# A change to a kernel

A Trainium2 kernel in raw Bass. Each change is traced through the code before it is run; then its result is given, and at the end why.

## The inputs

From the reference program:

~~~python
kernel_name = 'mk_decoder_postln_d2_seqx_r2_b5a53e'
~~~

The reference program's inputs, by name, type and shape:

~~~text
x: float32 [4, 1024, 512]
ctx_1024: float32 [4, 64, 512]
mask_Bx1xS2_if1: int32 [4, 1, 64]
L0_attn_Wq: float32 [512, 512]
L0_attn_Wk: float32 [512, 512]
L0_attn_Wv: float32 [512, 512]
L0_attn_Wo: float32 [512, 512]
L0_xattn_Wq: float32 [512, 512]
L0_xattn_bq: float32 [512]
L0_xattn_Wkv: float32 [512, 1024]
L0_xattn_bkv: float32 [1024]
L0_xattn_Wout: float32 [512, 512]
L0_xattn_bout: float32 [512]
L0_ffn_base_w: float32 [512, 512]
L0_ffn_base_b: float32 [512]
L0_ffn_lora_A: float32 [512, 8]
L0_ffn_lora_B: float32 [8, 8, 512]
L0_ffn_router_w: float32 [8, 512]
L0_ffn_router_b: float32 [8]
L1_attn_qkv_w: float32 [1536, 512]
L1_attn_qkv_b: float32 [1536]
L1_attn_proj_w: float32 [512, 512]
L1_attn_proj_b: float32 [512]
L1_ffn_w1: float32 [2048, 512]
L1_ffn_conv_w: float32 [2048, 1, 3]
L1_ffn_conv_b: float32 [2048]
L1_ffn_w2: float32 [512, 2048]
~~~

## The kernel

This version passes the check below. Parts that the changes do not touch are left out, as marked.

~~~python
from contextlib import ExitStack
import numpy as np
import concourse.bass as bass
from concourse import mybir
F32 = mybir.dt.float32
F32R = mybir.dt.float32r
BF16 = mybir.dt.bfloat16
F16 = mybir.dt.float16
F8 = mybir.dt.float8e4
I32 = mybir.dt.int32
ALU = mybir.AluOpType
ACT = mybir.ActivationFunctionType
AX = mybir.AxisListType
P = 128
B = 4
S = 1024
D = 512
H = 16
HD = D // H
C = D // P
G = P // HD
T = S // P
W = 2
WT = T // W
SK = 64
F = 2048
M = F // P
E8 = 8
# ... lines 29 to 34 left out
NEG = -1e30
ROUND = 12582912.0
OFFSET = 1536.0
SCALE = float(HD) ** -0.5
LORA_SCALE = 2.0
STAGE_A, STAGE_B, STAGE_C, STAGE_D, STAGE_E, STAGE_F = range(6)
# ... lines 41 to 44 left out
PROB_SLOTS = 8
# ... lines 46 to 51 left out
    ATTENDS += [(5 * _g, 0), (5 * _g, 1), (5 * _g + 1, 0), (5 * _g + 2, 0), (5 * _g + 2, 1), (5 * _g + 3, 0), (5 * _g + 3, 1), (5 * _g + 4, 0)]
def attend_name(i, k):
# ... lines 54 to 59 stand in the diff
        self.names, self.taken = [], 0
    def claim(self, pe, name):
        n = len(self.names)
        self.names.append(name)
        if n >= len(self.banks):
            pe.wait_ge(self.freed, n - len(self.banks) + 1)
        return self.banks[n % len(self.banks)]
    def take(self, eng, name):
        n = self.taken
        assert self.names[n] == name, (n, self.names[n], name)
        self.taken += 1
        eng.wait_ge(self.filled, n + 1)
        return self.banks[n % len(self.banks)]
    def peek(self, eng, name):
        n = self.names.index(name)
        eng.wait_ge(self.filled, n + 1)
        return self.banks[n % len(self.banks)]
    def count(self, name):
        return self.names.index(name) + 1
def schedule():
    steps = [("weight", 2), ("weight", 3), ("a_key", 0), ("a_query", 0), ("a_query", 1)]
    steps += [("a_value", t) for t in range(WT)]
    for i in range(len(GROUPS) + 2):
# ... lines 83 to 98 left out
        if i == 12:
            steps.append(("weight", 4))
        if i == 18:
# ... lines 102 to 112 stand in the diff
              ("c_out", 1), ("weight", 12)]
    steps += [("transpose", 3, t) for t in range(WT)] + [("d_project", 0)]
    steps += [("transpose", 3, t) for t in range(WT, T)] + [("bias", 3, 0), ("bias", 3, 1), ("d_project", 1)]
# ... lines 116 to 125 left out
    at = {}
    for s in range(NSUB):
        last = s == NSUB - 1
# ... lines 129 to 133 left out
        for offset, step in later:
            at.setdefault(M * (s + 1) + offset, []).append(step)
    for n, step in ((1, ("e_turn", 1)), (1, ("e_out", 1, 0)), (3, ("e_out", 1, 1)), (5, ("f_round", 1)), (7, ("f_turn", 1))):
# ... lines 137 to 145 left out
def load_ahead(sp, x, dram, sb, done):
    dst = sb["mixed"][:].rearrange("p w c n -> p (w c) n")
    for h in range(2):
        sp.dma_start(dst[:, WT * h:WT * h + WT, :], x.rearrange("(h t p) n -> h p t n", p=P, h=2)[h]).then_inc(done, 16)
    for i in range(AHEAD):
        sp.dma_start(sb["weights"][:, i], weight_rows(dram, i)).then_inc(done, 16)
def prologue(nc, ctx, dram, sb, banks):
    def sem(name):
        return ctx.enter_context(nc.semaphore(name))
    loaded, ahead, turned, turn_taken, summed, rows, total, unit, cast, rounded, tern, colsum, zeroed = (sem(n) for n in (
# ... lines 156 to 159 left out
    with nc.Block() as block:
        @block.sync
        def _(sp):
            for c in range(C):
                sp.dma_start(w1f[:, c, :], dram["w1"].rearrange("(c p) n -> c p n", p=P)[c]).then_inc(chunk_loaded[c], 16)
# ... lines 165 to 171 stand in the diff
            load_ahead(sp, dram["x"][0], dram, sb, ahead)
        @block.gpsimd
        def _(pool):
            nc.gpsimd.memset(sb["ones"][:], 1.0).then_inc(zeroed, 1)
            nc.gpsimd.memset(sb["half_pow"][:], -0.5).then_inc(zeroed, 1)
            nc.gpsimd.memset(sb["ones16"][:], 1.0).then_inc(zeroed, 1)
            nc.gpsimd.memset(sb["row_ones"][:], 1.0).then_inc(zeroed, 1)
            nc.gpsimd.memset(sb["off16"][:], -OFFSET / P).then_inc(zeroed, 1)
            nc.gpsimd.memset(sb["ctx_rows"][:], 0.0).then_inc(zeroed, 1)
# ... lines 181 to 188 stand in the diff
                src = w[:].rearrange("p a n -> p (a n)")
                for c in range(C):
                    act.wait_ge(chunk_loaded[i * C + c], 16)
                    if i + c:
# ... lines 193 to 206 stand in the diff
                    act.wait_ge(rounded, 2 * (i * C + c) + 2)
                    nc.scalar.activation(dst[:, c * 2048:(c + 1) * 2048], src[:, c * 2048:(c + 1) * 2048], ACT.Identity,
                                         bias=sb["minus_round"][:], saturate=False).then_inc(tern, 1)
        @block.vector
        def _(dve):
            for i, w in enumerate((w1f, w2f)):
                dve.wait_ge(summed, C * (i + 1))
                nc.vector.tensor_reduce(sb["abs_row"][:, i:i + 1], sb["abs_sum"][:, C * i:C * i + C],
                                        AX.X, ALU.add).then_inc(rows, 1)
# ... lines 216 to 220 left out
                nc.vector.reciprocal(inv, mean).then_inc(unit, 1)
                dve.wait_ge(unit, 2 * i + 2)
                src = w[:].rearrange("p a n -> p (a n)")
                for c in range(C):
                    n = C * i + c
                    part = src[:, c * 2048:(c + 1) * 2048]
                    nc.vector.tensor_scalar(part, part, inv, ROUND, ALU.mult, ALU.add).then_inc(rounded, 1)
                    dve.wait_ge(rounded, 2 * n + 1)
                    nc.vector.tensor_scalar(part, part, ROUND - 1.0, ROUND + 1.0, ALU.max, ALU.min).then_inc(rounded, 1)
            nc.vector.tensor_scalar(sb["unit127"][:], sb["unit"][:], 1.0 / 127.0, None, ALU.mult).then_inc(unit, 1)
            dve.wait_ge(colsum, 1)
# ... lines 232 to 243 stand in the diff
                    pe.wait_ge(turn_taken, t - 5)
                for c in range(C):
                    last = nc.tensor.transpose(banks[2 + t % 6][:, P * c:P * c + P],
# ... lines 247 to 253 left out
def sequence(nc, b, dram, sb, banks, sems):
    steps = schedule()
    q = sems
    act_ring = Ring(nc, banks[0:3], q["act_ring_filled"], q["act_ring_freed"])
    dve_ring = Ring(nc, banks[3:6], q["dve_ring_filled"], q["dve_ring_freed"])
# ... lines 259 to 265 stand in the diff
    mask_q = sb["masks"][:]
    weights = {name: sb["weights"][:, i % SLOTS] for i, name in enumerate(WEIGHTS)}
    last_use = {"a_k": ("a_key", C - 1), "a_v": ("a_value", WT - 1), "a_q": ("a_query", W * C - 1),
# ... lines 269 to 276 left out
    def taken(eng, name):
        ring = ring_of(name)
        eng.wait_ge(ring.freed, ring.count(name))
    def written(eng, name):
        ring = ring_of(name)
        eng.wait_ge(ring.filled, ring.count(name))
# ... lines 283 to 293 left out
    def a_turned(eng, i, j):
        if i >= TURN_SLOTS // G:
            eng.wait_ge(q["attended"], attends_until(i - TURN_SLOTS // G))
# ... lines 297 to 300 left out
    def normed(eng, stage, tiles):
        done, before = counter("x_normed", stage)
        eng.wait_ge(done, before + tiles)
    def heads(c):
        return slice(c * P, (c + 1) * P)
    def tokens(w):
        return slice(w * D, (w + 1) * D)
    def half_tiles(h):
        return range(WT // 2 * h, WT // 2 * (h + 1))
    def half_window(w, h):
        return [WT * w + t for t in half_tiles(h)]
    def scale_hidden(engine, eng, s, i):
        taken(eng, ("f_scale", s))
        y = sb["f_y"][:, s % 2, 2 * i:2 * i + 2, :]
# ... lines 315 to 326 stand in the diff
            mm = nc.tensor.matmul
            def project(bank, weight, g, rhs, n):
                for c in range(C):
                    last = mm(bank[:, 0:n], weights[weight][:, c, heads(g)], rhs(c), start=(c == 0), stop=(c == C - 1))
                return last
# ... lines 332 to 335 left out
            def out_rows(stage, w, weight, tiles=range(WT)):
                weight_ready(pe, weight)
                for t in tiles:
                    bank = dve_ring.claim(pe, (f"{'abcdef'[stage]}_out", w * WT + t))
                    rows(bank, lambda c: sb["mixed"][:, w, c, heads(t)], weight).then_inc(dve_ring.filled, 1)
# ... lines 341 to 345 left out
            for step in steps:
                kind, *arg = step
                if kind == "transpose":
                    stage, t = arg
# ... lines 350 to 407 left out
                elif kind == "a_attend":
# ... lines 409 to 420 left out
                    last.then_inc(q["attended"], 1)
# ... lines 422 to 428 left out
                elif kind == "a_out":
                    w, h = arg
                    pe.wait_ge(q["mixed_ready"], W * (C - 1) + w + 1)
                    out_rows(STAGE_A, w, "a_o", half_tiles(h))
                elif kind == "b_context":
                    weight_ready(pe, "b_k")
                    pe.wait_ge(q["ctx_loaded"], 48)
                    for g in range(C):
                        project(act_ring.claim(pe, ("b_key", g)), "b_k", g, lambda c: sb["ctxT"][:, c, 0:SK], SK)\
                            .then_inc(act_ring.filled, 1)
                    weight_ready(pe, "b_v")
# ... lines 440 to 507 stand in the diff
                        pe.wait_ge(q["c_loaded"], 16 * 5)
                    xT_ready(pe, 2, WT * w + WT - 1)
# ... lines 510 to 686 left out
        def _(act):
            run, copy = nc.scalar.activation, nc.scalar.copy
# ... lines 689 to 695 left out
            for step in steps:
                kind, *arg = step
                if kind == "transpose":
                    stage, t = arg
# ... lines 700 to 714 left out
                elif kind == "a_score":
                    i, = arg
                    for j in range(G):
                        slot = (G * i + j) % PROB_SLOTS
# ... lines 719 to 721 left out
                        act.wait_ge(q["a_maxed"], G * i + j + 1)
                        for n, qc, o in GROUPS[i]:
                            keys = P * (qc + 1)
                            last = run(sb["prob"][:, slot, o:o + keys], bank[:, o:o + keys], ACT.Exp,
                                       bias=sb["neg_max"][:, n, qc, j:j + 1], accum_out=sb["a_sum"][:, n, qc, j:j + 1])
                        last.then_inc(score_ring(j).freed, 1)
                elif kind == "a_turn":
                    i, j = arg
                    if j == 3:
                        dst = a_turned(act, i, j)
                        copy(dst, turn_act_ring.take(act, step)[:, 0:dst.shape[1]]).then_inc(turn_act_ring.freed, 1)
                elif kind == "a_divide":
                    n, = arg
                    if n > 0:
# ... lines 736 to 743 stand in the diff
                        for j in range(G):
                            r = slice(HD * j, HD * j + HD)
                            last = run(sb["b_k"][r, g, SK * j:SK * j + SK], bank[r, 0:SK], ACT.Identity,
# ... lines 747 to 768 stand in the diff
                elif kind == "c_route":
                    w, = arg
                    act.wait_ge(q["c_logits_ready"], w + 1)
                    run(sb["c_e"][:], sb["c_lg"][:], ACT.Exp).then_inc(q["c_exp_ready"], 1)
                elif kind == "d_project":
# ... lines 774 to 776 left out
                    for i, name in enumerate(("d_q", "d_k")):
                        dst = (sb["d_qT"], sb["d_kT"])[i]
                        for g in range(C):
                            run(dst[:, g, tokens(w)], act_ring.take(act, (name, w, g)), ACT.Sigmoid,
                                bias=sb["d_bias"][:, C * i + g:C * i + g + 1],
                                accum_out=sb["d_sum"][:, 1 - i, w, g:g + 1]).then_inc(act_ring.freed, 1)
                elif kind == "d_turn":
# ... lines 784 to 786 left out
                    copy(xT[:, t // 2, D * (t % 2):D * (t % 2) + D], act_ring.take(act, step)).then_inc(act_ring.freed, 1)
# ... lines 788 to 819 left out
                elif kind == "f_hidden":
# ... lines 821 to 827 left out
                    run(sb["f_a"][:, i, :], g[:, 1:SUB + 1], ACT.Identity, scale=sb["conv_w"][:, m, 1:2],
                        bias=sb["conv_b"][:, m:m + 1]).then_inc(q["f_tap_done"], 1)
# ... lines 830 to 836 left out
                elif kind == "f_quant":
# ... lines 838 to 841 left out
                    run(sb["f_hq"][:, s % 2, 4 * k:4 * k + 4, :], sb["f_y"][:, s % 2, 4 * k:4 * k + 4, :], ACT.Identity,
                        bias=sb["offset_col"][:]).then_inc(q["f_hq_ready"], 1)
        @block.vector
        def _(dve):
            v = nc.vector
            done = [0]
            def link(ins):
                done[0] += 1
                ins.then_inc(q["dve_step"], 1)
                dve.wait_ge(q["dve_step"], done[0])
# ... lines 852 to 871 left out
            def layer_norm(stage, tiles, residual):
                for i, t in enumerate(tiles):
                    add_and_stats(stage, t, residual)
                    if i:
                        normalise(stage, tiles[i - 1])
                normalise(stage, tiles[-1])
            def add_rows(stage):
                def residual(t, bank):
                    if stage == STAGE_A:
                        dve.wait_ge(q[f"x_loaded{t // WT}"], 16)
                    if stage in (STAGE_B, STAGE_C, STAGE_D):
                        dve.wait_ge(q["bias_added"], (stage - 1) * T + t + 1)
                    return v.tensor_tensor(x[:, t, :], bank, x[:, t, :], ALU.add)
                return residual
            def window(w):
                return range(WT * w, WT * w + WT)
# ... lines 888 to 891 left out
            blocks = sb["blocks"][:, None, :].broadcast_to([P, C, P])
# ... lines 893 to 898 left out
            for step in steps:
# ... lines 900 to 908 left out
                elif kind == "a_turn":
                    i, j = arg
                    if j < 3:
                        dst = a_turned(dve, i, j)
                        v.tensor_copy(dst, turn_ring.take(dve, step)[:, 0:dst.shape[1]]).then_inc(turn_ring.freed, 1)
                elif kind == "a_attend":
                    n, _ = attend_name(*arg)
                    if tuple(arg) == ATTENDS[4 * n + 3]:
# ... lines 917 to 920 left out
                        v.reciprocal(sb["a_rcp"][:, n % 2, :], sb["a_sum"][:, n].rearrange("p q j -> p (q j)")).then_inc(q["a_recip"], 1)
                elif kind == "a_divide":
                    n, = arg
                    taken(dve, step)
                    dve.wait_ge(q["attended"], 4 * n + 4)
                    v.tensor_tensor(sb["mixed"][:, n % W, n // W, :], a_heads, sb["recip"][:], ALU.mult)\
                        .then_inc(q["mixed_ready"], 1)
# ... lines 928 to 937 stand in the diff
                    for i in range(2):
                        r = slice(64 * i, 64 * i + 64)
                        o = sb["b_v"][r, :, HD * i:HD * i + HD]
# ... lines 941 to 985 stand in the diff
                    lg, mid, red, mx = sb["c_lg"], sb["c_mid"], sb["c_red"], sb["c_mx"]
                    if w == 0:
# ... lines 988 to 990 left out
                    v.tensor_scalar(mid[:], bank[:, :, E8:16], LORA_SCALE, None, ALU.mult).then_inc(dve_ring.freed, 1)
# ... lines 992 to 1031 left out
                elif kind == "d_spread":
                    n, = arg
                    w, i = divmod(n, 2)
                    for g in range(C):
                        src = sb[("d_qT", "d_kT")[i]][:, g, tokens(w)]
                        dst = sb["recip"][:] if i else sb["d_qn"][:, g, tokens(w)]
# ... lines 1038 to 1081 left out
                    v.tensor_tensor(sb["mixed"][:, w, g, :], bank, sb["d_inv"][:, g, :], ALU.mult)\
# ... lines 1083 to 1131 left out
                elif kind == "f_absmax":
                    s, half = arg
# ... lines 1134 to 1168 left out
        def _(pool):
            g_ = nc.gpsimd
            def rstd(stage, tiles):
                stats, before = counter("stats_ready", stage)
                ready, _ = counter("rstd_ready", stage)
                for t in tiles:
                    n = before + t
                    pool.wait_ge(stats, n + 1)
                    g_.tensor_scalar(sb["var"][:, t:t + 1], sb["stats"][:, t, 1:2], LN_EPS, None, ALU.add).then_inc(ready, 1)
                    pool.wait_ge(ready, 2 * n + 1)
                    g_.tensor_tensor(sb["rstd"][:, t:t + 1], sb["var"][:, t:t + 1], sb["half_pow"][:], ALU.pow)\
                        .then_inc(ready, 1)
            def add_first_tap(n):
# ... lines 1182 to 1184 left out
                g_.tensor_tensor(a, a, sb["f_z"][:, n % DEPTH, :], ALU.add).then_inc(q["f_conv_done"], 1)
            for step in steps:
# ... lines 1187 to 1193 stand in the diff
                            .then_inc(q["bias_added"], 1)
                elif kind == "a_attend":
                    n, _ = attend_name(*arg)
                    if tuple(arg) == ATTENDS[4 * n + 3]:
# ... lines 1198 to 1200 left out
                        g_.tensor_copy(sb["a_spread"][:].rearrange("p (i d) -> p i d", d=HD),
                                       sb["a_rcp"][:, n % 2, :, None].broadcast_to([P, WT * G, HD])).then_inc(q["a_spread"], 1)
                elif kind == "b_load":
                    pool.wait_ge(q["attended"], 4 * W * C)
                    for name in ("b_k", "b_v", "b_mask_row"):
                        g_.memset(sb[name][:], 0.0).then_inc(q["b_zeroed"], 1)
                elif kind == "c_load":
                    normed(pool, STAGE_A, T)
                    g_.memset(sb["c_gm"][:], 0.0).then_inc(q["c_pad"], 1)
# ... lines 1210 to 1218 stand in the diff
                    pool.wait_ge(q["f_unit_ready"], w + 1)
                    for t in range(WT):
                        g_.tensor_scalar(sb["f_diag"][:, w, t, :], ident[:], sb["f_ax"][:, w, t:t + 1], None, ALU.mult)\
# ... lines 1222 to 1233 left out
                if step == ("d_out", 0, 1):
                    written(pool, ("d_kv", C - 1))
                    g_.memset(sb["e_p"][:], 0.0).then_inc(q["e_pad"], 1)
# ... lines 1237 to 1243 left out
        def _(sp):
            def load(dst, src, done):
                sp.dma_start(dst, src).then_inc(q[done], 16)
            for step in steps:
                kind, *arg = step
                if kind == "weight":
# ... lines 1250 to 1253 left out
                    if i == SLOTS - 1:
# ... lines 1255 to 1257 left out
                        for h in range(2):
                            load(sb["ctxT"][:, :, SK * h:SK * h + SK], dram["ctxT"][b].rearrange("(c p) k -> p c k", p=P),
                                 "ctx_loaded")
                        load(sb["ctx_rows"][0:SK, :], dram["ctx"][b], "ctx_loaded")
# ... lines 1262 to 1273 stand in the diff
                    load(sb["c_rl"][:, :, E8:16], dram["c_lora_a"].rearrange("(c p) n -> p c n", p=P), "c_loaded")
                    load(sb["c_lb"][0:64, :], dram["c_lora_b"], "c_loaded")
# ... lines 1276 to 1292 left out
def place(nc):
    sb = {}
    at = [nc.sbuf_base + (-nc.sbuf_base) % 32]
    size = {F32: 4, F32R: 4, I32: 4, BF16: 2, F16: 2, F8: 1}
    def put(name, shape, dtype=F32):
        n = int(np.prod(shape)) * size[dtype]
        sb[name] = nc.alloc_sbuf_tensor_at(name, [P, *shape], dtype, offset=at[0])
        at[0] += n + (-n) % 32
# ... lines 1301 to 1305 left out
    put("row_ones", [P], BF16)
    put("ones", [P])
# ... lines 1308 to 1314 stand in the diff
    for name, shape in (("abs_sum", [2 * C]), ("abs_row", [2]), ("unit", [2]), ("unit_inv", [2]), ("unit127", [2]),
                        ("half_pow", [1]), ("offset_col", [1]), ("minus_round", [1]), ("flow_eps", [2])):
        put(name, shape)
    put("x", [T, D])
# ... lines 1319 to 1330 stand in the diff
            ("d_const", [3], F32), ("d_sink_const", [C], F32), ("d_esum", [W], F32), ("d_fac", [C], F32),
            ("e_mx", [WT], F32), ("e_r", [W, WT], F32),
# ... lines 1333 to 1336 left out
    room = at[0]
# ... lines 1338 to 1341 left out
    at[0] = room + 68 * 1024
    room2 = at[0]
    put("prob", [PROB_SLOTS, D])
    put("a_spread", [D])
    end = at[0]
# ... lines 1347 to 1349 left out
    def again(start, limit, *entries):
        at[0] = start
# ... lines 1352 to 1361 stand in the diff
    again(room2, end, ("d_inv", [4, D]), ("d_sel", [C, P]), ("d_blk", [2 * C, P]), ("d_thin", [3, C, HD]))
    again(weights + AHEAD * C * D * 4, end, ("f_xqT", [C, S + 2], BF16), ("f_unit", [S + 2]), ("f_g", [DEPTH, SUB + 2]), ("f_a", [DEPTH, SUB]), ("f_z", [DEPTH, SUB]),
# ... lines 1364 to 1368 left out
SEMAPHORES = (
    "act_ring_filled", "act_ring_freed", "dve_ring_filled", "dve_ring_freed",
# ... lines 1371 to 1377 stand in the diff
def program(nc, dram):
    with ExitStack() as ctx:
        psum = ctx.enter_context(nc.psum_tensor("psum", [P, 8, D], F32))
        banks = [psum[:, i, :] for i in range(8)]
        sb = place(nc)
        prologue(nc, ctx, dram, sb, banks)
        sems = {name: ctx.enter_context(nc.semaphore(name)) for name in SEMAPHORES}
        with nc.Fori(0, B) as b:
            sequence(nc, b, dram, sb, banks, sems)
            for s in sems.values():
                nc.sync.sem_clear(s)
            nc.all_engine_barrier()
# ... lines 1390 to 1406 stand in the diff
    wkv, bkv = a["L0_xattn_Wkv"], a["L0_xattn_bkv"]
# ... lines 1408 to 1414 stand in the diff
        "b_bo": a["L0_xattn_bout"][None],
        "c_w": a["L0_ffn_base_w"].T, "c_router": a["L0_ffn_router_w"].T, "c_lora_a": a["L0_ffn_lora_A"],
# ... lines 1417 to 1425 left out
def kernel(**inputs):
# ... lines 1427 to 1430 left out
    dram = {name: nc.dram_tensor(f"in_{name}", a.shape, mybir.dt.from_np(a.dtype), kind="ExternalInput").ap()
            for name, a in arrays.items()}
    dram["out"] = nc.dram_tensor("out", (B, S, D), F32, kind="ExternalOutput").ap()
# ... lines 1434 to 1436 left out
~~~

## The check

Each version is built for the chip and then run in the instruction-level simulator with its race detector on. The run must end, and the outputs must be finite and agree with the reference within bounds. A version can fail by a data race, a semaphore race, a deadlock, NaN or inf, wrong values, a read of memory that it has not written, or a refusal by the build. The simulator fills memory that was never written with NaN and refuses most reads of bytes that still belong to an earlier tile.

## Change 1, to the kernel above

~~~diff
--- before.py
+++ after.py
@@ -54,6 +54,9 @@
     return GROUPS[i][k][:2]
 def attends_until(i):
     return max(ATTENDS.index((i, k)) for k in range(len(GROUPS[i]))) + 1
+HALVES = [(w, t, half) for w in range(W) for t in range(WT) for half in range(2)]
+HALF_LAG = 2
+HALF_SLOTS = 4
 class Ring:
     def __init__(self, nc, banks, filled, freed):
         self.banks, self.filled, self.freed = banks, filled, freed
@@ -102,11 +105,20 @@
             steps.append(("weight", 5))
     steps += [("a_out", 0, 0), ("a_divide", W * C - 1), ("a_out", 0, 1)]
     steps += [("transpose", 1, t) for t in range(WT)]
-    steps += [("weight", 6), ("b_load",), ("a_out", 1, 0), ("a_out", 1, 1), ("b_context",), ("weight", 7), ("weight", 8), ("weight", 9),
-              ("b_query", 0)]
+    steps += [("weight", 6), ("b_load",), ("a_out", 1, 0), ("a_out", 1, 1), ("b_context",), ("weight", 7), ("weight", 8), ("weight", 9)]
+    steps += [("b_query", 0, g) for g in range(C)]
     steps += [("transpose", 1, t) for t in range(WT, T)]
-    steps += [("bias", 1, 0), ("bias", 1, 1), ("b_max", 0), ("b_query", 1), ("weight", 10), ("b_shift", 0), ("b_max", 1),
-              ("b_shift", 1), ("b_attend", 0), ("b_attend", 1), ("b_out", 0), ("c_load",), ("b_out", 1), ("weight", 11)]
+    steps += [("bias", 1, 0), ("bias", 1, 1), ("weight", 10)]
+    steps += [("b_score", *u) for u in HALVES[:HALF_LAG]]
+    among = {0: [("b_query", 1, 0)], 1: [("b_query", 1, 1)], 3: [("b_query", 1, 2)], 4: [("b_query", 1, 3)], 7: [("b_recip", 0)],
+             9: [("b_values", 0, 0)], 10: [("b_values", 0, 1)], 11: [("b_values", 0, 2)], 12: [("b_values", 0, 3)],
+             14: [("b_out", 0, 0)], 15: [("b_recip", 1)]}
+    for i, u in enumerate(HALVES):
+        if i + HALF_LAG < len(HALVES):
+            steps.append(("b_score", *HALVES[i + HALF_LAG]))
+        steps += [("b_turn", *u)] + among.get(i, [])
+    steps += [("b_out", 0, 1)] + [("b_values", 1, g) for g in range(C)]
+    steps += [("c_load",), ("b_out", 1, 0), ("b_out", 1, 1), ("weight", 11)]
     steps += [("transpose", 2, t) for t in range(WT)] + [("c_route", 0)]
     steps += [("transpose", 2, t) for t in range(WT, T)]
     steps += [("bias", 2, 0), ("bias", 2, 1), ("c_gate", 0), ("c_route", 1), ("c_out", 0), ("c_gate", 1), ("d_load",),
@@ -165,7 +177,7 @@
             for c in range(C):
                 sp.dma_start(w2f[:, 4 * c:4 * c + 4, :],
                              dram["w2"].rearrange("(c m p) n -> c p m n", p=P, m=4)[c]).then_inc(chunk_loaded[C + c], 16)
-            for name, dst in (("c_ident", sb["ident"]), ("c_blocks", sb["blocks"]), ("c_pairs", sb["pair_ones"]),
+            for name, dst in (("c_ident", sb["ident"]), ("c_blocks", sb["blocks"]),
                               ("cw", sb["conv_w"]), ("cb", sb["conv_b"])):
                 sp.dma_start(dst[:], dram[name]).then_inc(loaded, 16)
             sp.dma_start(sb["mask_f"][:], dram["c_masks"]).then_inc(loaded, 16)
@@ -181,8 +193,6 @@
             nc.gpsimd.memset(sb["offset_col"][:], OFFSET).then_inc(zeroed, 1)
             nc.gpsimd.memset(sb["minus_round"][:], -ROUND).then_inc(zeroed, 1)
             nc.gpsimd.memset(sb["flow_eps"][:], FLOW_EPS).then_inc(zeroed, 1)
-            for i in range(2):
-                nc.gpsimd.memset(sb["shift_rows"][:, i, :].bitcast(F32), 0.0).then_inc(zeroed, 1)
         @block.scalar
         def _(act):
             for i, w in enumerate((w1f, w2f)):
@@ -193,14 +203,14 @@
                         act.wait_ge(summed, i * C + c)
                     nc.scalar.activation(sb["abs_scratch"][:], src[:, c * 2048:(c + 1) * 2048], ACT.Abs,
                                          accum_out=sb["abs_sum"][:, i * C + c:i * C + c + 1]).then_inc(summed, 1)
-            act.wait_ge(loaded, 16 * 6)
+            act.wait_ge(loaded, 16 * 5)
             nc.scalar.copy(sb["ident16"][:], sb["ident"][:]).then_inc(cast, 1)
             nc.scalar.copy(sb["masks"][:], sb["mask_f"][:]).then_inc(cast, 1)
             for t in range(T):
                 act.wait_ge(turned, t + 1)
                 nc.scalar.copy(sb["xT"][:, :, P * t:P * t + P], banks[2 + t % 6].rearrange("p (c n) -> p c n", c=C))\
                     .then_inc(turn_taken, 1)
-            act.wait_ge(zeroed, 11)
+            act.wait_ge(zeroed, 9)
             for i, (w, dst) in enumerate(((w1f, sb["w1"]), (w2f, sb["w2"]))):
                 src, dst = (x[:].rearrange("p a n -> p (a n)") for x in (w, dst))
                 for c in range(C):
@@ -232,12 +242,12 @@
             nc.vector.tensor_copy(sb["col_sum"][:], banks[1]).then_inc(unit, 1)
         @block.tensor
         def _(pe):
-            pe.wait_ge(zeroed, 11)
+            pe.wait_ge(zeroed, 9)
             for i in range(2):
                 pe.wait_ge(rows, i + 1)
                 nc.tensor.matmul(banks[0][:, 2 * i:2 * i + 1], sb["ones"][:], sb["abs_row"][:, i:i + 1],
                                  start=True, stop=True).then_inc(total, 1)
-            pe.wait_ge(loaded, 16 * 6)
+            pe.wait_ge(loaded, 16 * 5)
             pe.wait_ge(ahead, 16 * 4)
             for t in range(T):
                 if t >= 6:
@@ -259,7 +269,7 @@
     last_ring = Ring(nc, banks[7:8], q["last_ring_filled"], q["last_ring_freed"])
     turn_ring = Ring(nc, banks[3:5], q["turn_ring_filled"], q["turn_ring_freed"])
     turn_act_ring = Ring(nc, banks[5:6], q["turn_act_ring_filled"], q["turn_act_ring_freed"])
-    heads_out, heads_sum = banks[6], banks[7]
+    b_heads = (banks[6], banks[7])
     x, xT, ident, ones = sb["x"], sb["xT"], sb["ident"], sb["ones"]
     x_next = sb["mixed"][:].rearrange("p w c n -> p (w c) n")
     a_heads = banks[6]
@@ -315,12 +325,6 @@
         if s == NSUB - 1 and i == 0:
             eng.wait_ge(q["f_scaled"], M // 2 * s)
         engine.tensor_tensor(y, y, sb["f_s2b"][:, None, :].broadcast_to([P, 2, SUB]), ALU.mult).then_inc(q["f_scaled"], 1)
-    def b_attended(eng, n):
-        w, g = divmod(n, C)
-        if g % 2:
-            written(eng, ("b_values", w, g))
-        else:
-            eng.wait_ge(q["attended"], 4 * W * C + n // 2 + 1)
     with nc.Block() as block:
         @block.tensor
         def _(pe):
@@ -440,68 +444,49 @@
                     rows(dve_ring.claim(pe, ("b_value",)), lambda c: sb["ctxT"][:, c, :], "b_v")\
                         .then_inc(dve_ring.filled, 1)
                 elif kind == "b_query":
-                    w, = arg
+                    w, g = arg
                     weight_ready(pe, "b_q")
                     xT_ready(pe, 1, WT * w + WT - 1)
-                    for g in range(C):
-                        project(act_ring.claim(pe, ("b_query", w, g)), "b_q", g, lambda c: xT[:, c, tokens(w)], D)\
-                            .then_inc(act_ring.filled, 1)
-                elif kind == "b_max":
-                    w, = arg
+                    project(act_ring.claim(pe, step), "b_q", g, lambda c: xT[:, c, tokens(w)], D).then_inc(act_ring.filled, 1)
+                elif kind == "b_score":
+                    w, t, half = arg
                     taken(pe, ("b_query", w, C - 1))
                     pe.wait_ge(q["b_mask_ready"], 3)
-                    pe.wait_ge(q["b_sel_ready"], 1)
+                    bank = dve_ring.claim(pe, step)
+                    mm(bank, sb["row_ones"][:], sb["b_mask_row"][:], start=True, stop=False)
+                    for i in range(2):
+                        last = mm(bank[:, 256 * i:256 * i + 256], sb["b_q"][:, 2 * half + i, w * D + P * t:w * D + P * t + P],
+                                  sb["b_k"][:, 2 * half + i, :], start=False, stop=(i == 1))
+                    last.then_inc(dve_ring.filled, 1)
+                elif kind == "b_turn":
+                    i = HALVES.index(tuple(arg))
+                    pe.wait_ge(q["b_exp_ready"], i + 1)
+                    bank = act_ring.claim(pe, step)
+                    for k in range(4):
+                        last = nc.tensor.transpose(bank[:, heads(k)], sb["b_prob"][:, i % HALF_SLOTS, heads(k)], ident[:])
+                    last.then_inc(act_ring.filled, 1)
+                elif kind == "b_values":
+                    w, g = arg
+                    n = C * w + g
+                    taken(pe, ("b_value",))
+                    taken(pe, ("b_turn", w, WT - 1, 1))
+                    if n < 2:
+                        pe.wait_ge(q["mixed_ready"], W * C)
+                    else:
+                        pe.wait_ge(q["b_mixed"], n - 1)
+                    for a in range(2):
+                        last = mm(b_heads[n % 2][64 * a:64 * a + 64, :], sb["b_v"][:, 2 * g + a, :], sb["b_turned"][:, w, 2 * g + a, :],
+                                  start=True, stop=True)
+                    last.then_inc(q["b_attended"], 1)
+                    pe.wait_ge(q["b_spread_ready"], n + 1)
+                    bank = act_ring.claim(pe, step)
                     for t in range(WT):
-                        for half in range(2):
-                            bank = dve_ring.claim(pe, ("b_max", w, t, half))
-                            mm(bank, sb["row_ones"][:], sb["b_mask_row"][:], start=True, stop=False)
-                            for i in range(2):
-                                g = 2 * half + i
-                                last = mm(bank[:, 256 * i:256 * i + 256], sb["b_q"][:, g, w * D + P * t:w * D + P * t + P],
-                                          sb["b_k"][:, g, :], start=False, stop=(i == 1))
-                            last.then_inc(dve_ring.filled, 1)
-                elif kind == "b_shift":
-                    w, = arg
-                    pe.wait_ge(q["b_max_ready"], w + 1)
-                    bank = dve_ring.claim(pe, step)
-                    for t in range(WT):
-                        last = nc.tensor.transpose(bank[0:H, heads(t)], sb["b_neg_max"][:, t, :], ident[:])
-                    last.then_inc(dve_ring.filled, 1)
-                elif kind == "b_attend":
-                    w, = arg
-                    def attend_b(g):
-                        taken(pe, ("b_score", w, g, 1))
-                        if g % 2:
-                            sums, out = (dve_ring.claim(pe, (name, w, g)) for name in ("b_sums", "b_values"))
-                        else:
-                            sums, out = heads_sum, heads_out
-                            pe.wait_ge(q["mixed_ready"], W * C + (C * w + g) // 2)
-                        for a in range(2):
-                            last = mm(sums[64 * a:64 * a + 64, :], sb["pair_ones"][:], sb["b_exp"][:, (2 * g + a) % 4, :],
-                                      start=True, stop=True)
-                        if g % 2:
-                            last.then_inc(dve_ring.filled, 1)
-                        for a in range(2):
-                            last = mm(out[64 * a:64 * a + 64, :], sb["b_v"][:, 2 * g + a, :], sb["b_exp"][:, (2 * g + a) % 4, :],
-                                      start=True, stop=True)
-                        last.then_inc(dve_ring.filled if g % 2 else q["attended"], 1)
-                    taken(pe, ("b_shift", w))
-                    taken(pe, ("b_value",))
-                    for g in range(C):
-                        for a in range(2):
-                            bank = act_ring.claim(pe, ("b_score", w, g, a))
-                            mm(bank, sb["b_k"][:, g, P * a:P * a + P], sb["b_q"][:, g, tokens(w)],
-                               start=True, stop=False)
-                            mm(bank, sb["sel_b"][:, 2 * g + a, :], sb["shift_rows"][:, w, :],
-                               start=False, stop=True).then_inc(act_ring.filled, 1)
-                        if g > 0:
-                            attend_b(g - 1)
-                    attend_b(C - 1)
+                        last = nc.tensor.transpose(bank[:, heads(t)], sb["b_spread"][:, n % 2, heads(t)], ident[:])
+                    last.then_inc(act_ring.filled, 1)
                 elif kind == "b_out":
-                    w, = arg
-                    pe.wait_ge(q["mixed_ready"], W * C + C // 2 * (w + 1))
-                    taken(pe, ("b_values", w, C - 1))
-                    out_rows(STAGE_B, w, "b_o")
+                    w, h = arg
+                    pe.wait_ge(q["b_mixed"], C * (w + 1))
+                    out_rows(STAGE_B, w, "b_o", half_tiles(h))
                 elif kind == "c_route":
                     w, = arg
                     if w == 0:
@@ -736,8 +721,7 @@
                         act.wait_ge(q["mixed_ready"], n)
                     copy(sb["recip"][:], act_ring.take(act, step)).then_inc(act_ring.freed, 1)
                 elif kind == "b_context":
-                    act.wait_ge(q["b_loaded"], 16 * 7)
-                    copy(sb["sel_b"][:], sb["sel_b_f"][:]).then_inc(q["b_sel_ready"], 1)
+                    act.wait_ge(q["b_loaded"], 16 * 5)
                     act.wait_ge(q["b_zeroed"], 3)
                     for g in range(C):
                         bank = act_ring.take(act, ("b_key", g))
@@ -747,22 +731,23 @@
                                        bias=sb["b_bias"][r, C + g:C + g + 1])
                         last.then_inc(act_ring.freed, 1)
                 elif kind == "b_query":
-                    w, = arg
-                    for g in range(C):
-                        run(sb["b_q"][:, g, tokens(w)], act_ring.take(act, ("b_query", w, g)), ACT.Identity,
-                            bias=sb["b_bias"][:, g:g + 1]).then_inc(act_ring.freed, 1)
-                elif kind == "b_attend":
-                    w, = arg
-                    if w == 0:
-                        act.wait_ge(q["b_mask_ready"], 3)
-                    for g in range(C):
-                        for a in range(2):
-                            bank = act_ring.take(act, ("b_score", w, g, a))
-                            n = C * w + g
-                            if n >= 2:
-                                b_attended(act, n - 2)
-                            run(sb["b_exp"][:, (2 * g + a) % 4, :], bank, ACT.Exp, scale=SCALE,
-                                bias=sb["b_mask_col"][:]).then_inc(act_ring.freed, 1)
+                    w, g = arg
+                    run(sb["b_q"][:, g, tokens(w)], act_ring.take(act, step), ACT.Identity,
+                        bias=sb["b_bias"][:, g:g + 1]).then_inc(act_ring.freed, 1)
+                elif kind == "b_score":
+                    i = HALVES.index(tuple(arg))
+                    slot = sb["b_prob"][:, i % HALF_SLOTS, :]
+                    taken(act, step)
+                    run(slot, slot, ACT.Exp, scale=SCALE).then_inc(q["b_exp_ready"], 1)
+                elif kind == "b_turn":
+                    w, t, half = arg
+                    copy(sb["b_turned"][:, w, 4 * half:4 * half + 4, heads(t)],
+                         act_ring.take(act, step).rearrange("p (k n) -> p k n", k=4)).then_inc(act_ring.freed, 1)
+                elif kind == "b_values":
+                    n = C * arg[0] + arg[1]
+                    if n >= 2:
+                        act.wait_ge(q["b_mixed"], n - 1)
+                    copy(sb["b_recip_rows"][:, n % 2, :], act_ring.take(act, step)).then_inc(act_ring.freed, 1)
                 elif kind == "c_gate":
                     w, = arg
                     copy(sb["c_gmT"][:], act_ring.take(act, step)).then_inc(act_ring.freed, 1)
@@ -928,10 +913,10 @@
                 elif kind == "a_out":
                     layer_norm(STAGE_A, half_window(*arg), add_rows(STAGE_A))
                 elif kind == "b_context":
-                    dve.wait_ge(q["b_loaded"], 16 * 7)
+                    dve.wait_ge(q["b_loaded"], 16 * 5)
                     dve.wait_ge(q["b_zeroed"], 3)
-                    v.tensor_scalar(sb["b_mask_col"][:], sb["b_mask_col_i"][:], 0, NEG, ALU.is_equal, ALU.mult)\
-                        .then_inc(q["b_mask_ready"], 1)
+                    link(v.tensor_scalar(sb["b_seen"][:], sb["b_mask_all"][:], 0, None, ALU.not_equal))
+                    v.tensor_reduce(sb["b_any"][:], sb["b_seen"][:], AX.X, ALU.max).then_inc(q["b_mask_ready"], 1)
                     v.tensor_scalar(sb["b_mask_row"][0:1, :], sb["b_mask_row_i"][0:1, :], 0, NEG, ALU.is_equal, ALU.mult)\
                         .then_inc(q["b_mask_ready"], 1)
                     bank = dve_ring.take(dve, ("b_value",))
@@ -941,45 +926,43 @@
                         head = lambda a: a.rearrange("p (n k) -> p n k", k=2 * HD)[:, :, HD * i:HD * i + HD]
                         last = v.tensor_tensor(o, head(bank[r, :]), head(sb["b_bias_v"][r, :]), ALU.add)
                         last.then_inc(dve_ring.freed if i else q["b_mask_ready"], 1)
-                elif kind == "b_max":
-                    w, = arg
-                    for t in range(WT):
-                        for half in range(2):
-                            bank = dve_ring.take(dve, ("b_max", w, t, half))
-                            if w == 1 and t + half == 0:
-                                taken(dve, ("b_shift", 0))
-                            v.tensor_reduce(sb["b_neg_max"][:, t, 8 * half:8 * half + 8],
-                                            bank.rearrange("p (h k) -> p h k", h=8), AX.X, ALU.max, negate=True)\
-                                .then_inc(dve_ring.freed, 1)
-                    dve.wait_ge(dve_ring.freed, dve_ring.taken)
-                    v.scalar_tensor_tensor(sb["b_neg_max"][:], sb["b_neg_max"][:], -0.1 * NEG, sb["b_neg_max"][:],
-                                           ALU.is_lt, ALU.mult).then_inc(q["b_max_ready"], 1)
-                elif kind == "b_shift":
-                    w, = arg
-                    v.tensor_copy(sb["shift_rows"][0:H, w, :], dve_ring.take(dve, step)[0:H, :])\
+                elif kind == "b_score":
+                    i = HALVES.index(tuple(arg))
+                    bank = dve_ring.take(dve, step).rearrange("p (h k) -> p h k", k=SK)
+                    slot = sb["b_prob"][:, i % HALF_SLOTS, :].rearrange("p (h k) -> p h k", k=SK)
+                    if i >= 2:
+                        taken(dve, ("b_score", *HALVES[i - 2]))
+                    link(v.tensor_reduce(sb["b_max"][:, i % 2, :], bank, AX.X, ALU.max))
+                    if i >= HALF_SLOTS:
+                        written(dve, ("b_turn", *HALVES[i - HALF_SLOTS]))
+                        dve.wait_ge(q["b_summed"], i - HALF_SLOTS + 1)
+                    v.tensor_tensor(slot, bank, sb["b_max"][:, i % 2, :, None].broadcast_to([P, 8, SK]), ALU.subtract)\
                         .then_inc(dve_ring.freed, 1)
-                elif kind == "b_attend":
-                    w, = arg
-                    for g in range(C):
-                        odd = g % 2 == 1
-                        if odd:
-                            dve.wait_ge(q["mixed_ready"], W * C + (C * w + g) // 2 + 1)
-                        elif w + g > 0:
-                            dve.wait_ge(dve_ring.freed, dve_ring.count(("b_values",) + divmod(C * w + g - 1, C)))
-                        b_attended(dve, C * w + g)
-                        sums = dve_ring.take(dve, ("b_sums", w, g)) if odd else heads_sum
-                        floor = v.tensor_scalar(sb["recip"][:], sums, 1e-30, None, ALU.max)
-                        if odd:
-                            floor.then_inc(dve_ring.freed, 1)
-                            dve.wait_ge(dve_ring.freed, dve_ring.taken)
-                        else:
-                            link(floor)
-                        link(v.reciprocal(sb["recip"][:], sb["recip"][:]))
-                        out = dve_ring.take(dve, ("b_values", w, g)) if odd else heads_out
-                        v.tensor_tensor(sb["mixed"][:, w, g, :], out, sb["recip"][:], ALU.mult)\
-                            .then_inc(dve_ring.freed if odd else q["mixed_ready"], 1)
+                elif kind == "b_turn":
+                    w, t, half = arg
+                    i = HALVES.index(tuple(arg))
+                    if w == 1 and t + half == 0:
+                        dve.wait_ge(q["b_recip"], 1)
+                    dve.wait_ge(q["b_exp_ready"], i + 1)
+                    v.tensor_reduce(sb["b_sum"][:, 2 * half:2 * half + 2, t, :],
+                                    sb["b_prob"][:, i % HALF_SLOTS, :].rearrange("p (g j k) -> p g j k", g=2, j=G),
+                                    AX.X, ALU.add).then_inc(q["b_summed"], 1)
+                elif kind == "b_recip":
+                    w, = arg
+                    dve.wait_ge(q["b_summed"], 2 * WT * (w + 1))
+                    if w == 1:
+                        dve.wait_ge(q["b_spread_ready"], C)
+                    link(v.reciprocal(sb["b_rcp"][:], sb["b_sum"][:].rearrange("p c t j -> p (c t j)")))
+                    v.tensor_scalar(sb["b_rcp"][:], sb["b_rcp"][:], sb["b_any"][:], None, ALU.mult).then_inc(q["b_recip"], 1)
+                elif kind == "b_values":
+                    w, g = arg
+                    n = C * w + g
+                    taken(dve, step)
+                    dve.wait_ge(q["b_attended"], n + 1)
+                    v.tensor_tensor(sb["mixed"][:, w, g, :], b_heads[n % 2], sb["b_recip_rows"][:, n % 2, :], ALU.mult)\
+                        .then_inc(q["b_mixed"], 1)
                 elif kind == "b_out":
-                    layer_norm(STAGE_B, window(arg[0]), add_rows(STAGE_B))
+                    layer_norm(STAGE_B, half_window(*arg), add_rows(STAGE_B))
                 elif kind == "c_route":
                     w, = arg
                     bank = dve_ring.take(dve, step)[:, 0:16 * WT].rearrange("p (t k) -> p t k", t=WT)
@@ -1187,7 +1170,7 @@
                 kind, *arg = step
                 if kind == "bias":
                     stage, w = arg
-                    pool.wait_ge(q[f"{'abcd'[stage]}_loaded"], 16 * {1: 7, 2: 5, 3: 4}[stage])
+                    pool.wait_ge(q[f"{'abcd'[stage]}_loaded"], 16 * {1: 5, 2: 5, 3: 4}[stage])
                     for t in range(WT * w, WT * w + WT):
                         taken(pool, ("transpose", stage, t))
                         g_.tensor_tensor(x[:, t, :], x[:, t, :], sb[f"{'abcd'[stage]}_bias_o"][:], ALU.add)\
@@ -1210,9 +1193,19 @@
                     pool.wait_ge(q["c_pad"], 1)
                     g_.memset(sb["c_lb"][64:P, :], 0.0).then_inc(q["c_pad"], 1)
                     pool.wait_ge(q["c_pad"], 2)
-                elif kind in ("b_out", "c_out"):
-                    rstd("abc".index(kind[0]), range(WT * arg[0], WT * arg[0] + WT))
-                elif kind in ("a_out", "d_out", "e_out"):
+                elif kind == "b_recip":
+                    w, = arg
+                    pool.wait_ge(q["b_recip"], w + 1)
+                    for g in range(C):
+                        n = C * w + g
+                        if n >= 2:
+                            written(pool, ("b_values", (n - 2) // C, (n - 2) % C))
+                        g_.tensor_copy(sb["b_spread"][:, n % 2, :].rearrange("p (i d) -> p i d", d=HD),
+                                       sb["b_rcp"][:, WT * G * g:WT * G * (g + 1), None].broadcast_to([P, WT * G, HD]))\
+                            .then_inc(q["b_spread_ready"], 1)
+                elif kind == "c_out":
+                    rstd(STAGE_C, range(WT * arg[0], WT * arg[0] + WT))
+                elif kind in ("a_out", "b_out", "d_out", "e_out"):
                     rstd("abcde".index(kind[0]), half_window(*arg))
                 elif kind == "f_round":
                     w, = arg
@@ -1262,12 +1255,10 @@
                 elif kind == "b_load":
                     sp.wait_ge(q["attended"], 4 * W * C)
                     load(sb["b_bias"][:], dram["b_bias"], "b_loaded")
-                    load(sb["sel_b_f"][:], dram["c_sel_b"], "b_loaded")
                     load(sb["b_bias_v"][:], dram["b_bv"].to_broadcast([P, D]), "b_loaded")
                     load(sb["b_bias_o"][:], dram["b_bo"].to_broadcast([P, D]), "b_loaded")
                     load(sb["b_mask_row_i"][0:1, :], dram["mask_row"][b], "b_loaded")
-                    for h in range(2):
-                        load(sb["b_mask_col_i"][SK * h:SK * h + SK, :], dram["mask_col"][b], "b_loaded")
+                    load(sb["b_mask_all"][:], dram["mask_row"][b][:, 0:SK].to_broadcast([P, SK]), "b_loaded")
                 elif kind == "c_load":
                     normed(sp, STAGE_A, T)
                     load(sb["c_rl"][:, :, 0:E8], dram["c_router"].rearrange("(c p) n -> p c n", p=P), "c_loaded")
@@ -1308,7 +1299,6 @@
     put("ones16", [P], F16)
     put("off16", [P], F16)
     put("blocks", [P])
-    put("pair_ones", [64])
     put("col_sum", [D], F16)
     put("conv_w", [M, 3])
     put("conv_b", [M])
@@ -1319,12 +1309,11 @@
     put("xT", [C, S])
     put("mixed", [W, C, D])
     put("recip", [D])
-    put("shift_rows", [2, D], F32R)
     put("ctxT", [C, P])
     put("ctx_rows", [D])
     for name, shape, dtype in (
             ("neg_max", [W * C, WT, G], F32), ("a_sum", [W * C, WT, G], F32), ("a_rcp", [2, WT * G], F32), ("bn", [T, 6], F32), ("stats", [T, 2], F32), ("var", [T], F32), ("rstd", [T], F32),
-            ("b_bias", [2 * C], F32), ("b_mask_col_i", [1], I32), ("b_mask_col", [1], F32), ("b_neg_max", [WT, H], F32),
+            ("b_bias", [2 * C], F32), ("b_mask_all", [SK], I32), ("b_seen", [SK], F32), ("b_any", [1], F32), ("b_max", [2, E8], F32), ("b_sum", [C, WT, G], F32), ("b_rcp", [C * WT * G], F32),
             ("c_rl", [C, 16], F32), ("c_rb", [E8], F32), ("c_lg", [WT, E8], F32), ("c_mid", [WT, E8], F32), ("c_e", [WT, E8], F32),
             ("c_gate16", [WT, E8], BF16), ("c_red", [WT], F32), ("c_mx", [WT], F32),
             ("d_bias", [2 * C], F32), ("d_sum", [2, W, C], F32), ("d_sum2", [2, W, C], F32), ("d_tot", [C], F32),
@@ -1352,10 +1341,9 @@
         for entry in entries:
             put(*entry)
         assert at[0] <= limit, (entries[0][0], at[0] - limit)
-    again(room, room2, ("b_k", [C, G * SK]), ("b_v", [2 * C, 64]), ("b_q", [C, S]), ("b_exp", [4, D]),
-          ("b_mask_row", [D], BF16), ("b_bias_v", [D]), ("b_bias_o", [D]), ("b_mask_row_i", [D], I32),
-          ("sel_b", [2 * C, P], F32R), ("sel_b_f", [2 * C, P]))
-    assert at[0] <= room + 48 * 1024
+    again(room, room2, ("b_k", [C, G * SK]), ("b_v", [2 * C, 64]), ("b_q", [C, S]), ("b_prob", [HALF_SLOTS, D]),
+          ("b_turned", [W, 2 * C, D]), ("b_mask_row", [D], BF16), ("b_bias_v", [D]), ("b_mask_row_i", [D], I32))
+    again(room2 + 8 * 1024, end, ("b_bias_o", [D]), ("b_spread", [2, D]), ("b_recip_rows", [2, D]))
     again(room2, end, ("c_lb", [D]), ("c_gm", [WT, P]), ("c_gmT", [D]), ("c_bias_o", [D]))
     again(room, room2, ("d_kT", [C, S]), ("d_qT", [C, S]), ("d_v", [T, D]), ("d_qn", [C, S]), ("d_bias_v", [D]),
           ("d_bias_o", [D]))
@@ -1371,7 +1359,8 @@
     "ahead_loaded", "x_loaded0", "x_loaded1", "ctx_loaded", "weight_loaded0", "weight_loaded1", "weight_loaded2", "weight_loaded3",
     "b_loaded", "c_loaded", "d_loaded", "last_ring_filled", "last_ring_freed", "turn_ring_filled", "turn_ring_freed",
     "turn_act_ring_filled", "turn_act_ring_freed", "a_maxed", "a_recip", "a_spread", "attended", "mixed_ready",
-    "stats_ready", "rstd_ready", "x_normed", "stats_ready_late", "rstd_ready_late", "x_normed_late", "bias_added", "dve_step", "b_zeroed", "b_sel_ready", "b_mask_ready", "b_max_ready",
+    "stats_ready", "rstd_ready", "x_normed", "stats_ready_late", "rstd_ready_late", "x_normed_late", "bias_added", "dve_step", "b_zeroed", "b_mask_ready", "b_exp_ready", "b_summed",
+    "b_recip", "b_spread_ready", "b_attended", "b_mixed",
     "c_pad", "c_logits_ready", "c_exp_ready", "c_gated", "d_weights_ready", "d_inverse_ready", "d_logits_ready", "d_e_ready", "d_v_weighed",
     "e_pad", "e_exp_ready", "f_pad", "f_xq_ready", "f_diag_ready", "f_unit_ready", "f_tap_done", "f_tap2_done", "f_conv_done", "f_silu_done",
     "f_absmax_ready", "f_scaled", "f_hq_ready", "f_out_filled", "f_out_taken", "stored")
@@ -1390,17 +1379,12 @@
 def constants():
     ident = np.eye(P, dtype=np.float32)
     blocks = np.kron(np.eye(G), np.ones((HD, HD))).astype(np.float32)
-    pairs = np.kron(np.eye(2), np.ones((SK, HD))).astype(np.float32)
-    sel_b = np.zeros((P, 2 * C, P), np.float32)
-    for p in range(H // 2):
-        sel_b[2 * p, p, 0:SK] = 1.0
-        sel_b[2 * p + 1, p, SK:2 * SK] = 1.0
     sel_d = np.zeros((P, C, P), np.float32)
     for g in range(C):
         for j in range(G):
             sel_d[HD * g + E8 * j, g, HD * j:HD * j + HD] = 1.0
     masks = np.triu(np.full((P, P), NEG), 1).astype(np.float32)
-    return {"c_ident": ident, "c_blocks": blocks, "c_pairs": pairs, "c_sel_b": sel_b, "c_sel_d": sel_d, "c_masks": masks}
+    return {"c_ident": ident, "c_blocks": blocks, "c_sel_d": sel_d, "c_masks": masks}
 def layout(inputs):
     a = {k: np.asarray(v) for k, v in inputs.items()}
     qkv, qkv_b = a["L1_attn_qkv_w"], a["L1_attn_qkv_b"]
@@ -1408,7 +1392,7 @@
     column = lambda v: v.reshape(-1, P).T
     out = {
         "x": a["x"], "x_next": np.roll(a["x"], -1, 0), "ctx": a["ctx_1024"], "ctxT": a["ctx_1024"].transpose(0, 2, 1),
-        "mask_row": np.tile(a["mask_Bx1xS2_if1"], (1, 1, 8)), "mask_col": a["mask_Bx1xS2_if1"].transpose(0, 2, 1),
+        "mask_row": np.tile(a["mask_Bx1xS2_if1"], (1, 1, 8)),
         "a_q": a["L0_attn_Wq"].T, "a_k": a["L0_attn_Wk"].T, "a_v": a["L0_attn_Wv"].T, "a_o": a["L0_attn_Wo"].T,
         "b_q": a["L0_xattn_Wq"], "b_k": wkv[:, :D], "b_v": wkv[:, D:], "b_o": a["L0_xattn_Wout"],
         "b_bias": np.concatenate([column(a["L0_xattn_bq"]), column(bkv[:D])], 1), "b_bv": bkv[None, D:],
~~~

### Trace

1. Hunks in order.
- Adds `HALVES` (16 triples (w,t,half)), `HALF_LAG` 2, `HALF_SLOTS` 4.
- Schedule: `b_query` per g; new steps `b_score`, `b_turn`, `b_recip`, `b_values`; halved `b_out`; `c_load` moved.
- Prologue: drops the `c_pairs` load and two memsets; `loaded` 6→5, `zeroed` 11→9.
- `b_heads` (banks 6, 7) replaces `heads_out`, `heads_sum`; `b_attended` helper goes.
- PE, ACT, DVE, Pool branches of stage B rewritten over `b_prob`, `b_turned`, `b_max`, `b_sum`, `b_rcp`, `b_spread`, `b_recip_rows`, `b_any`.
- `b_loaded` 7→5; SP loads `b_mask_all`.
- Layout and semaphores changed, constants and inputs trimmed to match.

2. Counts. Memsets printed: ones, half_pow, ones16, row_ones, off16, ctx_rows, offset_col, minus_round, flow_eps: 9. Loads: ident, blocks, conv_w, conv_b, mask_f: 5. `b_loaded`: bias, bias_v, bias_o, mask_row_i, mask_all: 5, and all three waiters use 5. `b_mask_ready`: b_any, mask_row and the i=0 half of b_v give 3, as PE waits. These agree.

3. Space. Region `room`: b_k 4, b_v 2, b_q 16, b_prob 8, b_turned 32, b_mask_row 1, b_bias_v 2, b_mask_row_i 2 KiB: 67 KiB = 68608 bytes against 69632. Second region: 8192 + 2048 + 4096 + 4096 = 18432; `end` is room2 + 16384 + 2048 = 18432. It fits exactly, and the assert is `<=`. The fixed part shrinks (`shift_rows` alone is 4096 bytes).

4. Does the new layout write over live data? The `room` entries of stage A are left out; the old 48 KiB assert is gone. SP and Pool start with `wait_ge(q["attended"], 4 * W * C)`, 32, all attends. `b_bias_o` lies on prob slot 4, `b_spread` on slots 5 and 6, `b_recip_rows` on slot 7 and `a_spread`. The prob reads precede the attends through the turn rings. `a_spread` is read by the a_divide transposes, whose bank ACT itself takes before it writes `b_recip_rows`. The C buffers take 8 KiB at room2, exactly below the +8 KiB start, so the early `c_load` does not touch B. The D buffers do overlap B; d_load's own waits are left out, but SP passes ("weight", 11) first, whose slot previously held the weight four earlier.

5. Score ring by hand. DVE score i: bank 3..5, `b_max` slot i%2, prob slot i%4. i=0: reduce is linked, then subtract increments `dve_ring.freed`. i=4: waits `written(b_turn 0)` and `b_summed` 1; DVE's step order is score 4, turn 2, with turn 0 already issued after score 2, so 1 arrives. i=15: needs b_turn 11 and b_summed 12; score 15 precedes turn 13, so turns 0..12 are issued. `b_max` reuse at i waits on score i−2's freed. This is consistent.

6. PE turn i waits `b_exp_ready` i+1. ACT's exp waits on `taken(act, step)`, the DVE subtract. ACT has issued score i before turn i. PE's score i+2 claims a bank freed by DVE score i−1, which needs for its prob slot only turn i−5. No cycle. The prob slot is read by PE transposes and the DVE sum after exp; the overwriting subtract waits for both. No unordered access.

7. Is the layout of values right? Score columns are 256·i + 64·j + k, so each 128-column block is a head pair; block k of half goes to `b_turned[:, w, 4*half+k]`, pair 4·half+k. `b_values` g uses pairs 2g+a into partitions 64a, matching head 4g+2a. `b_sum` is [C, WT, G]; `b_rcp` slice 16g:16g+16 is (t j), spread to 512 columns (t j d), and transposing block t puts (j d) on partitions and tokens on columns, as `mixed[:, w, g, :]` has. Correct.

8. Masked rows: a masked key gives about −1e30 minus a finite maximum, exp 0. With all keys masked the difference is finite, the sum is positive, and `b_any` 0 multiplies the reciprocal to 0. No NaN. The linked `b_seen` closes the read-after-write on DVE, which the Trainium skill's Vector page warns the pipeline drain does not make safe; `reciprocal` is linked before the in-place multiply too. `b_any` reaches the later read through PE's wait on `b_mask_ready` 3.

9. `b_sum` reuse: DVE turn 8 waits `b_recip` 1, issued by the step after turn 7. `b_rcp` rewriting waits `b_spread_ready` 4. Pool's w=0 copies n=2, 3 need values (0,0) and (0,1), issued after i=9 and 10. Met.

10. Suspected deadlock at the tail: Pool runs `b_recip` 1 before `b_out` (0,1), while PE and DVE run `b_out` (0,1) before values (1,g). Pool n=4, 5 need values (0,2), (0,3): done. n=6 needs `written(b_values 1,0)`, n=7 needs (1,1). DVE may sit in layer_norm of `b_out` (0,1), waiting for Pool's rstd. PE's out_rows needs only `dve_ring` banks: out 2 needs score 15's freed, out 3 needs out 0's; both come first. PE values n=4 waits `b_mixed` 3, n=5 waits 4; four came from w=0. It waits `b_spread_ready` 5 and 6, from Pool n=4, 5. Both transposes fill, so Pool finishes n=7 and reaches rstd for `b_out` (0,1). PE n=6 waits `b_mixed` 5, which DVE then gives. The cycle does not close.

11. PSUM banks 6 and 7: n<2 waits `mixed_ready` 8, the last DVE read of `a_heads`; later n waits `b_mixed` n−1, the read of n−2. ACT copies into `b_recip_rows` only after `b_mixed` n−1 as well. DVE reads after `b_attended` n+1 and the freed copy. The two halves start at partitions 0 and 64, different quadrants; the PSUM page says groups in different quadrants of one bank are independent.

12. Removed increments: stage B no longer raises `attended` or `mixed_ready`. Printed later waits on them need at most 32 and 8. Waits in left-out stage D lines cannot be checked. `ring_of` is left out too; `b_score` has changed ring, so the function must follow the names.

13. Weights: ("weight", 10) now precedes the `b_query` 1 steps on SP; SP may block there, but PE needs only weights already loaded, so it advances. Ring names match: `claim(pe, step)` and `take(act, step)` use the same tuples in the same step order.

14. Weighing: no printed line yields a fault. The riskiest access is the Pool copy into `b_spread` and the tail order around it, closed by `written(pool, ("b_values", ...))` together with `pe.wait_ge(q["b_mixed"], n - 1)`. Residual risk lies in unseen uses of removed names and counts. The forecast is a pass.

Verdict before the run: it passes the check (chance of passing: 82 in 100).

### Result

The version passed the check.

## Why change 1 passed

A near version failed with a data race:

~~~text
RaceCondition: Single-core race (core 0)
WRITE(b_bias_o_134) without proper synchronization with prior op READ(a_spread_120) which is PE instruction #999, but this WRITE is only synchronized with PE instructions through #990. The current op is SDMA packets on HWDGE queue of SP (qSPDynamicHW) engines 0,1,2,3,4,5,6,7,8,9,10,11,12,13,14,15 (#29 on engine 0).
Prior Instruction I-1805 :  PE Matmult wait:S[act_ring_freed]>=81 out=[dt.float32@psum_set+1024:[[4096, 128], [1, 128]]] in=[dt.float32@ident_51_set:[[128, 128], [1, 128]], dt.float32@a_spread_120_set:[[512, 128], [1, 128]]] start_tensor_calc=True stop_tensor_calc=True is_transpose=True tile_size=(128, 128) tile_position=(0, 0) 
[cut]
~~~

From that version to this one:

~~~diff
--- before.py
+++ after.py
@@ -1344,5 +1344,5 @@
     again(room, room2, ("b_k", [C, G * SK]), ("b_v", [2 * C, 64]), ("b_q", [C, S]), ("b_prob", [HALF_SLOTS, D]),
           ("b_turned", [W, 2 * C, D]), ("b_mask_row", [D], BF16), ("b_bias_v", [D]), ("b_mask_row_i", [D], I32))
-    again(room2 + 8 * 1024, end, ("b_spread", [2, D]), ("b_recip_rows", [2, D]), ("b_bias_o", [D]))
+    again(room2 + 8 * 1024, end, ("b_bias_o", [D]), ("b_spread", [2, D]), ("b_recip_rows", [2, D]))
     again(room2, end, ("c_lb", [D]), ("c_gm", [WT, P]), ("c_gmT", [D]), ("c_bias_o", [D]))
     again(room, room2, ("d_kT", [C, S]), ("d_qT", [C, S]), ("d_v", [T, D]), ("d_qn", [C, S]), ("d_bias_v", [D]),
~~~

The easiest place to break is the layout `again(room2 + 8 * 1024, end, ("b_bias_o", [D]), ("b_spread", [2, D]), ("b_recip_rows", [2, D]))`. `prob` fills room2 to +16384 bytes and `a_spread` the next 2048. In the passing order `b_bias_o` lies at +8192, on prob slot 4. SP fills it after only `sp.wait_ge(q["attended"], 4 * W * C)`, which follows the last use of `prob`.

The near version put `b_bias_o` last, at +16384, exactly on `a_spread`. The schedule has `("a_divide", W * C - 1)` after the attends, and the message shows a PE transpose reading `a_spread`, PE instruction #999, likely from that step. The load was synchronized only through #990, so the DMA could overwrite rows still being read.

Now the second slot of `b_recip_rows` covers `a_spread`. Its writer is ACT, which earlier ran `copy(sb["recip"][:], act_ring.take(act, step))`; that take waits for the a_divide transposes to be filled.

The rule, from the message and the code: a wait on `attended` covers PE work up to the last attend, so it cannot guard a buffer that PE reads later.

On a chip. No chip run of this version is shown, and a pass in the simulator leaves that open.

The trace in hindsight. The forecast was right. Step 4 decided it: it placed `b_bias_o` on prob slot 4 and `b_recip_rows` on slot 7 and `a_spread`, and closed the latter with the bank that ACT takes first. The recount agrees: 68608 against 69632 bytes, 18432 of 18432, nine memsets, five loads, three `b_mask_ready` increments.

Step 14 ranks `b_spread` as the riskiest access; the near run shows that the placement from step 4 was the sharper one. Step 4 on the D buffers and the weight slots, and step 12 on stage D waits and `ring_of`, rest on left-out lines; the pass settles these doubts for the simulator only.

To carry over. When buffers are laid over an earlier stage's memory, check for each one that its first writer's wait covers the last reader of those exact bytes; swapping the order of entries in one region can move a DMA target onto a buffer that is read later than the semaphore it waits on.
